# A change to a kernel

A Trainium2 kernel in raw Bass. Each change is traced through the code before it is run; then its result is given, and at the end why.

## The inputs

From the reference program:

~~~python
kernel_name = 'mk_decoder_postln_d1_seqx_r4_9ef18f'
~~~

The reference program's inputs, by name, type and shape:

~~~text
x: float32 [16, 128, 256]
ctx_1024: float32 [16, 128, 256]
L0_attn_wq_lin: float32 [256, 256]
L0_attn_bq_lin: float32 [256]
L0_attn_wk_lin: float32 [256, 256]
L0_attn_bk_lin: float32 [256]
L0_attn_wv_lin: float32 [256, 256]
L0_attn_bv_lin: float32 [256]
L0_attn_wq_loc: float32 [256, 256]
L0_attn_bq_loc: float32 [256]
L0_attn_wk_loc: float32 [256, 256]
L0_attn_bk_loc: float32 [256]
L0_attn_wv_loc: float32 [256, 256]
L0_attn_bv_loc: float32 [256]
L0_attn_wo: float32 [256, 256]
L0_attn_bo: float32 [256]
L0_attn_wg1: float32 [768, 256]
L0_attn_bg1: float32 [256]
L0_attn_wg2: float32 [256, 256]
L0_attn_bg2: float32 [256]
L0_attn_rel_bias: float32 [129, 16]
L0_attn_ln_g: float32 [256]
L0_attn_ln_b: float32 [256]
L0_xattn_Wq: float32 [256, 256]
L0_xattn_Wk: float32 [256, 256]
L0_xattn_Wv: float32 [256, 256]
L0_xattn_Wo: float32 [256, 256]
L0_ffn_router_weight: float32 [32, 256]
L0_ffn_router_bias: float32 [32]
L0_ffn_gate_w: float32 [32, 128, 256]
L0_ffn_up_w: float32 [32, 128, 256]
L0_ffn_down_w: float32 [32, 256, 128]
L0_ffn_shared_gate_w: float32 [256, 256]
L0_ffn_shared_up_w: float32 [256, 256]
L0_ffn_shared_down_w: float32 [256, 256]
~~~

## The kernel

This version passes the check below. Parts that the changes do not touch are left out, as marked.

~~~python
from contextlib import ExitStack
import concourse.bass as bass
import numpy as np
from concourse import mybir
F32 = mybir.dt.float32
F16 = mybir.dt.float16
BF16 = mybir.dt.bfloat16
ALU = mybir.AluOpType
ACT = mybir.ActivationFunctionType
AX_X = mybir.AxisListType.X
U32 = mybir.dt.uint32
P = 128
D = 256
KT = D // P
NB = 16
# ... lines 16 to 25 left out
EI = 128
EW = 6 * EI
PIECES = ((0, 1, 2), (3, 4))
NCH = NB // 2
FIRST_SH = 17
# ... lines 31 to 43 left out
NEG = -1e30
# ... lines 45 to 51 left out
C_SG, C_SU, C_SD = 1024, 1280, 1536
# ... lines 53 to 55 left out
FRONT_WORDS = 28 * D + 4 * VROW
# ... lines 57 to 63 left out
W_PIECES = [(0, c * WCHUNK, WCHUNK) for c in (*FIRST_PIECES, *range(NPROJ, W1COLS // WCHUNK))] + [(1, c, 228) for c in range(0, W2COLS, 228)]
# ... lines 65 to 68 left out
def wait(eng, sem, value):
    if not isinstance(value, int) or value > 0:
        eng.wait_ge(sem, value)
def live(n, count=NB):
# ... lines 73 to 75 left out
def unrolled(lag, step, count=NB):
    for i in range(count + lag):
        step(i, i % 2, i // 2)
class Turns:
    def __init__(self, orders, lags, reads, emptied, counts={}, every={}):
        self.orders, self.lags, self.reads, self.emptied, self.counts, self.every = orders, lags, reads, emptied, counts, every
    def wait(self, pe, use, n):
        i = n + self.lags[use]
        for order in self.orders:
            k = order.index(use) if use in order else 0
            while use in order and i + k // len(order) >= 0:
                k -= 1
                prev = order[k % len(order)]
                tile = i + k // len(order) - self.lags[prev]
                each = self.every.get(prev, 1)
                if 0 <= tile < self.counts.get(prev, NB) and (tile + 1) % each == 0:
                    pe.wait_ge(self.emptied[prev], self.reads.get(prev, 1) * (tile + 1) // each)
                    break
def decoder_kernel(nc, x, ctx_t, wcat, vecs, rowvecs, rel_bias, consts, masks, experts, rbias_d, out):
    es = ExitStack()
    with es:
        def sb(name, shape, dt=F32, st=es):
            return st.enter_context(nc.sbuf_tensor(name, shape, dt))
        stage_sems = []
        def sem(name):
            stage_sems.append(nc.alloc_semaphore(name=name))
            return stage_sems[-1]
        banks = [es.enter_context(nc.psum_tensor(f"bank{i}", [P, 512], F32)) for i in range(8)]
# ... lines 104 to 118 left out
        front = sb("front", [P, FRONT_WORDS], F16)
# ... lines 120 to 142 left out
        front_filled = {u: sem(f"xps_{u}") for u in ("XT", "XPQ", "XPK", "XPV")}
        front_emptied = {u: sem(f"xrd_{u}") for u in ("XT", "XPQ", "XPK", "XPV")}
# ... lines 145 to 158 left out
        with ExitStack() as st:
# ... lines 160 to 221 left out
            LAGS = {"PJ3": 3, "P0": 4, "PJ4": 2, "P1": 4, "KV0": 4, "KV1": 4, "PJ1": 3, "TT": 5, "WO": 7, "S0": 3, "S1": 3, "S2": 3,
                    "S3": 3, "Z2": 6, "P2": 4, "PJ2": 2, "PJ5": 2, "T": 0, "P3": 4, "Z1": 5, "NUM": 4}
            ORDERS = [["PJ4", "S3"],
# ... lines 225 to 255 left out
            with nc.Block() as block:
                @block.sync
                def _(sp):
                    def piece(c):
                        t, col, width = W_PIECES[c]
# ... lines 261 to 290 left out
                def _(pool):
# ... lines 292 to 304 left out
                    def low_part(c):
                        t, col, width = W_PIECES[c]
# ... lines 307 to 426 left out
                def _(act):
                    def high_part(c):
                        t, col, width = W_PIECES[c]
                        act.wait_ge(w_in[c % WB], 16 * (c // WB + 1))
                        act.activation(w_parts[0][t][:, :, col:col + width], wst[:, c % WB, :, 0:width], ACT.Copy).then_inc(w_hi_done, 1)
                    for c in range(3):
                        t, col, width = W_PIECES[c]
# ... lines 434 to 482 left out
                    def exps(n, g):
                        if live(n):
                            act.wait_ge(sc_part[g], (GH - 1) * (n + 1))
                            act.wait_ge(sc_rd[g], n + 1)
                            for j in range(GH):
                                done = act.activation(sc[:, g, j], sc[:, g, j], ACT.Exp, bias=mn[:, n % 2, g, j:j + 1], scale=-1.0)
# ... lines 489 to 602 left out
                def _(dve):
                    def low_part(c):
                        t, col, width = W_PIECES[c]
# ... lines 606 to 674 left out
                    def maxes(n, g):
                        if live(n):
# ... lines 677 to 680 left out
                            for j in range(GH):
                                dve.tensor_tensor_reduce(
                                    out=sc[:, g, j], in0=sc_bank[g][:, j * P:(j + 1) * P], in1=rel[:, g, j],
                                    scale=-1.0, scalar=-NEG, op0=ALU.add, op1=ALU.min, accum_out=mn[:, n % 2, g, j:j + 1]
# ... lines 685 to 743 left out
                            dve.scalar_tensor_tensor(xk_lo[:, n, :, b], front_room["XPK"][:, 0:D].rearrange("p (k t) -> p k t", k=KT), par[:, b:b + 1],
                                                     xk_hi[:, n, :, b], ALU.mult, ALU.subtract).then_inc(front_emptied["XPK"], 1)
# ... lines 746 to 786 left out
                def _(pe):
# ... lines 788 to 790 left out
                    def scores(n):
                        if live(n):
# ... lines 793 to 797 left out
                            for m in range(KT):
                                for t, (qq, kk) in enumerate(((q_hi, k_hi), (q_hi, k_lo), (q_lo, k_hi))):
                                    for j in range(NG):
                                        r = slice(32 * j, 32 * j + 32)
                                        done = pe.matmul(sc_bank[j][:, m * 2 * P:(m + 1) * 2 * P], qq[r, s, m],
# ... lines 803 to 887 left out
                    def gate1(n):
                        if live(n):
# ... lines 890 to 894 left out
                            for m in range(KT):
                                t = 0
                                for w, hp in ((w_hi, 0), (w_lo, 0), (w_hi, 1)):
                                    for k in range(6):
                                        part = (lwT_hi, lwT_lo)[hp][:, s, k] if k < 4 else hT[:, n, hp, k - 4]
                                        col = C_WG1 + (k // 2) * D + m * P
# ... lines 901 to 947 left out
                    W, C = (w2_hi, w2_lo), (c_hi, c_lo)
# ... lines 949 to 1007 left out
        c.sem, c.banks, c.x_rows, c.y_rows = sem, banks, x_rows, y_rows
        c.xs, c.xT, c.w_hi, c.w_lo = xs, hT, w2_hi, w2_lo
# ... lines 1010 to 1015 left out
        c.front_filled, c.front_emptied, c.front = front_filled, front_emptied, front
# ... lines 1017 to 1019 left out
        c.count = sb("count", [P, NE])
        c.pad_block, c.padded = pad_block, padded
        c.scattered = [sem(f"scattered{k}") for k in range(RR)]
        c.fill_row, c.fill_r, c.filled = sb("fill_row", [P, NE], U32), sem("fill_r"), [sem(f"filled{k}") for k in range(PAD_GROUPS)]
# ... lines 1024 to 1026 left out
def chain(eng, sem, per, n):
    done = [0]
    def link(instruction):
        done[0] += 1
        instruction.then_inc(sem, 1)
        eng.wait_ge(sem, per * n + done[0])
        assert done[0] <= per
# ... lines 1034 to 1036 left out
def cross_attention(nc, c, ctx_t, experts, consts, rbias_d, out):
    sem, banks, xs, w_hi, w_lo, ident, par, neghalf = c.sem, c.banks, c.xs, c.w_hi, c.w_lo, c.ident, c.par, c.neghalf
# ... lines 1039 to 1041 left out
    x1, x1T, cst, c_hi, c_lo = c.x1, c.x1T, c.cst, c.c_hi, c.c_lo
    xq_hi, xq_lo, xk_hi, xk_lo, xv, xv_heads = c.xq_hi, c.xq_lo, c.xk_hi, c.xk_lo, c.xv, c.xv_heads
    shared = c
# ... lines 1045 to 1053 stand in the diff
        xmv = s2("xmv", [P, 2, 2])
        xvar = s2("xvar", [P, 2, 1])
        xrstd = s2("xrstd", [P, 2, 1])
        xshift = s2("xshift", [P, 2, 1])
# ... lines 1058 to 1081 stand in the diff
            return room[u][:, 0:D].rearrange("p (k t) -> p k t", k=KT)
        def of_heads(u):
            return room[u][:, 0:D].rearrange("p (h d) -> p h d", h=NH)
# ... lines 1085 to 1127 left out
        with ExitStack() as until_tiles:
            def s2u(name, shape, dt=F32):
                return until_tiles.enter_context(nc.sbuf_tensor(name, shape, dt))
# ... lines 1131 to 1135 left out
        layer = expert_layer(nc, c, st, consts, out)
# ... lines 1137 to 1143 left out
        def pad_rows(eng, kind, first, end):
            eng.wait_ge(shared.fill_r, 1)
            eng.wait_ge(shared.padded, 32)
            _, rows = nc.values_load_multi_w_load_instructions(
                shared.fill_row[0:1, first:end], engines=[kind], min_val=0, max_val=NE * CAP - P,
                skip_runtime_bounds_check_because="an expert's rows start at a multiple of CAP and are at most CAP - P")
            for e, v in enumerate(rows, first):
                eng.dma_start(shared.x_rows[bass.ds(v, P), :].rearrange("(a b) w -> a (b w)", a=PAD_PARTS),
                              shared.pad_block.rearrange("(a b) w -> a (b w)", a=PAD_PARTS)).then_inc(shared.filled[e * PAD_GROUPS // NE], 16)
        with nc.Block() as block:
            @block.sync
            def _(sp):
# ... lines 1156 to 1163 left out
                def spread_rows(n):
                    if live(n):
                        q = n % RR
                        sp.wait_ge(xhl_lo, n + 1)
                        wait(sp, shared.scattered[q], 16 * TOPK * (n // RR))
                        sp.dma_start(rows4[:, q, :, 0:D], xhl[:, n % 4].bitcast(U32).rearrange("p s d -> p (s d)").unsqueeze(1).to_broadcast([P, TOPK, D])
                                     ).then_inc(spread[q], 16)
                for i in range(NB + 7):
                    context(i + 1)
                    spread_rows(i - 7)
# ... lines 1174 to 1180 stand in the diff
                for t, v in ((gsum[:, :, NGRP:], PAD), (grep[:], PAD), (cand[:, :, NE:], PAD), (crep[:], PAD)):
                    pool.memset(t, v).then_inc(ones_set, 1)
                def c_low(n):
                    if FRONT <= n < NB:
                        pool.wait_ge(chi_r, n + 1)
                        wait(pool, filled["XPK"], n - 1)
                        wait(pool, filled["XPV"], n - 1)
                        pool.tensor_tensor(c_lo[:, n % 2], cst[:, n % 2], c_hi[:, n % 2], ALU.subtract).then_inc(clo_r, 1)
                def we_low(n):
                    if live(n):
                        k = 0
                        for j, piece in enumerate(PIECES[k]):
                            pool.wait_ge(we_hi_done[k], len(PIECES[k]) * n + j + 1)
                            pool.tensor_tensor(pair(shared.we_lo, piece, n), arrived(piece), pair(shared.we_hi, piece, n), ALU.subtract
                                               ).then_inc(we_lo_done[k], 1)
                def pow_(n):
                    if live(n):
# ... lines 1198 to 1200 left out
                        pool.tensor_scalar(xvar[:, s], xmv[:, s, 1:2], LN_EPS, None, ALU.add).then_inc(xln_var, 1)
# ... lines 1202 to 1204 left out
                        pool.tensor_scalar(xshift[:, s], xmv[:, s, 0:1], xrstd[:, s], -1.0, ALU.mult, ALU.mult).then_inc(xln_shift, 1)
                def xhl_low(n):
                    if live(n):
                        pool.wait_ge(xhl_hi, n + 1)
                        pool.tensor_tensor(xhl[:, n % 4, 1], xs[:, n], xhl[:, n % 4, 0], ALU.subtract).then_inc(xhl_lo, 1)
# ... lines 1210 to 1233 left out
            def _(act):
# ... lines 1235 to 1266 left out
                def minT_(n):
                    if live(n):
# ... lines 1269 to 1271 left out
                        act.activation(minT[:], room["MT"][:].bitcast(BF16)[:, 0:P], ACT.Copy).then_inc(emptied["MT"], 1)
                def exps(n, g):
                    if live(n):
                        act.wait_ge(xscT_ps[g], n + 1)
                        wait(act, xpv_ps, 4 * n - 2 + 2 * (g // 2))
                        act.activation(pT[:, g], scT_bank[g][:].rearrange("p (h q) -> p h q", h=GH), ACT.Exp, scale=-1.0).then_inc(xp_r[g], 1)
                def oT_(n):
                    if live(n):
                        act.wait_ge(xpv_ps, 4 * (n + 1))
                        wait(act, xo_ps, n)
                        act.activation(oT[:], room["OT"][:], ACT.Copy).then_inc(emptied["OT"], 1)
                def aT_high(n):
                    if live(n):
                        act.wait_ge(filled["XT2"], n + 1)
                        wait(act, filled["XWO"], n - 1)
                        act.activation(aT[:, n % 2, 0], features("XT2"), ACT.Copy).then_inc(aThi_r, 1)
                def x2(n):
                    if live(n):
                        s = n % 2
                        act.wait_ge(xln_shift, n + 1)
                        act.activation(xs[:, n], room["XWO"][:, 0:D], ACT.Identity, scale=xrstd[:, s], bias=xshift[:, s]).then_inc(x2_ready, 1)
                def xhl_high(n):
                    if live(n):
                        act.wait_ge(x2_ready, n + 1)
                        wait(act, filled["TX"], n - 3)
                        wait(act, spread[(n - 4) % RR], 16 * ((n - 4) // RR + 1))
                        act.activation(xhl[:, n % 4, 0], xs[:, n], ACT.Copy).then_inc(xhl_hi, 1)
                def x2T_(n):
                    if live(n):
                        act.wait_ge(filled["TX"], n + 1)
                        act.activation(shared.xT[:, n], flipped("TX"), ACT.Copy).then_inc(emptied["TX"], 1)
                def logits_exp(n):
                    if live(n):
# ... lines 1305 to 1332 stand in the diff
                    exps(i - 3, 0)
                    exps(i - 3, 1)
                    exps(i - 3, 2)
# ... lines 1336 to 1343 stand in the diff
                dve.wait_ge(rc_in, 64)
                dve.wait_ge(ones_set, 4)
                dve.tensor_copy(shared.count[:], shared.first[:]).then_inc(count_set, 1)
# ... lines 1347 to 1352 left out
                def min_parts(n):
                    if live(n):
# ... lines 1355 to 1359 left out
                        dve.tensor_tensor(min_hl[:, :, GH:2 * GH], mnx[:, n % 2], min_hl[:, :, 0:GH], ALU.subtract).then_inc(min_lo_r, 1)
                def xk_low(n):
                    if FRONT <= n < NB:
                        wait(dve, xscT_ps[NG - 1], n - 1)
                        dve.wait_ge(xkhi_r, 2 * (n + 1))
                        for b in range(2):
                            dve.scalar_tensor_tensor(xk_lo[:, n % 2, :, b], features("XPK"), par[:, b:b + 1], xk_hi[:, n % 2, :, b],
                                                     ALU.mult, ALU.subtract).then_inc(emptied["XPK"], 1)
                def xq_low(n):
                    if FRONT <= n < NB:
                        dve.wait_ge(xqhi_r, n + 1)
                        dve.scalar_tensor_tensor(xq_lo[:, n % 2], features("XPQ"), -QK_SCALE, xq_hi[:, n % 2], ALU.mult, ALU.subtract
                                                 ).then_inc(emptied["XPQ"], 1)
                def x1T_low(n):
                    if FRONT_X <= n < NB:
                        dve.wait_ge(x1hi_r, n + 1)
                        dve.tensor_tensor(x1T[:, n % 2, 1], features("XT"), x1T[:, n % 2, 0], ALU.subtract).then_inc(emptied["XT"], 1)
# ... lines 1377 to 1379 left out
                        dve.tensor_tensor(aT[:, n % 2, 1], features("XT2"), aT[:, n % 2, 0], ALU.subtract).then_inc(emptied["XT2"], 1)
# ... lines 1381 to 1398 left out
                def st(n):
                    if live(n):
                        s = n % 2
                        dve.wait_ge(filled["XWO"], n + 1)
                        wait(dve, xln_mv, n - 1)
                        dve.bn_stats(xstats[:, s], room["XWO"][:, 0:D]).then_inc(xln_stat, 1)
                        dve.wait_ge(xln_stat, n + 1)
                        wait(dve, x2_ready, n - 1)
                        dve.bn_aggr(xmv[:, s], xstats[:, s]).then_inc(xln_mv, 1)
# ... lines 1408 to 1452 left out
                def weights(n):
                    if pair_done(n):
                        link = chain(dve, weight_step, WEIGHT_STEPS, n // 2)
                        dve.wait_ge(mask_step, MASK_STEPS * (n // 2 + 1))
                        link(dve.scalar_tensor_tensor(wraw[:], cout[:, :, 0:NE], TAKEN, score[:], ALU.is_equal, ALU.mult))
                        link(dve.tensor_reduce(wsum[:], wraw[:], AX_X, ALU.add))
                        link(dve.tensor_scalar(wsum[:], wsum[:], 1e-20, None, ALU.add))
                        link(dve.reciprocal(winv[:], wsum[:]))
                        link(dve.scalar_tensor_tensor(wt[:], wraw[:], ROUTE_SCALE, winv[:].unsqueeze(2).to_broadcast([P, 2, NE]), ALU.mult, ALU.mult))
                def places(n):
                    if pair_done(n):
                        link = chain(dve, place_step, PLACE_STEPS, n // 2)
                        dve.wait_ge(filled["CN"], n // 2 + 1)
                        link(dve.tensor_tensor(slots[:], room["CN"][:, 0:2 * NE].rearrange("p (s e) -> p s e", s=2),
                                               shared.count[:].unsqueeze(1).to_broadcast([P, 2, NE]), ALU.add))
                        dve.tensor_tensor(shared.count[:], room["CN"][:, 2 * NE:3 * NE], shared.count[:], ALU.add).then_inc(emptied["CN"], 1)
                        link(dve.tensor_tensor(ykey[:], slots[:], selc[:], ALU.mult))
                        dve.wait_ge(emptied["CN"], n // 2 + 1)
                def slots_(n):
                    if pair_done(n):
# ... lines 1473 to 1476 left out
                        dve.tensor_scalar(slot_ix[:, n - 1:n + 1], y8[:, :, 0:TOPK], -1.0, None, ALU.add).then_inc(slot_step, 1)
                        for b in (n - 1, n):
                            wait(dve, shared.scattered[b % RR], 16 * TOPK * (b // RR))
                            dve.tensor_copy(rows4[:, b % RR, :, D:D + 1], dest_f[:, b].unsqueeze(2)).then_inc(slot_step, 1)
                def payload(n):
                    if pair_done(n):
# ... lines 1483 to 1485 left out
                        dve.wait_ge(pay_step, start + 1)
                        dve.tensor_tensor(wpick[:], wpick[:], wt[:].unsqueeze(2).to_broadcast([P, 2, TOPK, NE]), ALU.mult).then_inc(pay_step, 1)
# ... lines 1488 to 1510 stand in the diff
                    mins(i - 3, 3)
# ... lines 1512 to 1517 stand in the diff
                    weights(i - 7)
                    places(i - 7)
# ... lines 1520 to 1525 stand in the diff
                    groups(i - 6)
# ... lines 1527 to 1533 stand in the diff
                        layer.count_tiles(dve)
                    if i == NB + 8:
                        layer.add_up_tiles(dve)
                    if i == NB + 9:
                        layer.tables(dve)
                layer.on_vector(dve)
            @block.tensor
            def _(pe):
                pe.wait_ge(shared.front_set, 4)
                pe.wait_ge(rc_in, 64)
                pe.wait_ge(shared.id16_r, 1)
                pe.wait_ge(shared.idb_r, 3 + GH)
                W = (w_hi, w_lo)
                C = (c_hi, c_lo)
                def products(u, lhs, rhs, tiles, width, first=True):
                    for m in range(tiles):
                        t = 0
                        for x_, y_ in ((0, 0), (0, 1), (1, 0)):
                            for k in range(KT):
                                last = pe.matmul(room[u][:, m * width:(m + 1) * width], lhs(x_, k, m), rhs(y_, k, m),
                                                 start=first and t == 0, stop=t == 5)
                                t += 1
                    last.then_inc(filled[u], 1)
                def flip(u, source):
                    for part in range(2):
                        for k in range(KT):
                            last = pe.transpose(flipped(u)[:, part, k], source[:, part, k * P:(k + 1) * P], shared.ident16[:])
                    last.then_inc(filled[u], 1)
                def x1_T(n):
                    if FRONT_X <= n < NB:
                        wait_turn(pe, "XT", n)
# ... lines 1565 to 1583 left out
                def scores(n, groups):
                    if live(n):
# ... lines 1586 to 1590 left out
                        for m in range(KT):
                            for t, (qq, kk) in enumerate(PRODUCTS):
                                for j in groups:
                                    r = slice(32 * j, 32 * j + 32)
                                    done = pe.matmul(sc_bank[j][:, m * 2 * P:(m + 1) * 2 * P], qq[r, s, m],
                                                     kk[r, s, m].rearrange("p b t -> p (b t)"), start=t == 0, stop=t == 2)
                                    if m == KT - 1 and t == 2:
                                        done.then_inc(xsc_ps[j], 1)
# ... lines 1599 to 1603 left out
                def scores_T(n, groups):
                    if live(n):
# ... lines 1606 to 1609 left out
                        for m in range(KT):
                            for b in range(2):
                                at = slice((2 * m + b) * P, (2 * m + b + 1) * P)
                                for t, (qq, kk) in enumerate(PRODUCTS):
# ... lines 1614 to 1616 left out
                                for j in groups:
                                    r = slice(32 * j, 32 * j + 32)
                                    done = pe.matmul(scT_bank[j][:, at], pick_min[r, 2 * m + b], minT[r], start=False, stop=True)
                                    if m == KT - 1 and b == 1:
                                        done.then_inc(xscT_ps[j], 1)
                def weighted(n, g, m):
                    if live(n):
                        if m == 0:
                            pe.wait_ge(xp_r[g], n + 1)
                            pe.wait_ge(xp_r[g + 1], n + 1)
# ... lines 1627 to 1632 stand in the diff
                            last = pe.matmul(room["OT"][VW * k:VW * (k + 1), r * P:(r + 1) * P],
                                             xv[:, n % 2, (4 * r + k) * (HD + 1):(4 * r + k) * (HD + 1) + VW], pT[:, j, 2 * m + b],
                                             start=True, stop=True)
                        last.then_inc(xpv_ps, 1)
                def heads_back(n):
                    if live(n):
                        pe.wait_ge(emptied["OT"], n + 1)
                        wait(pe, xpv_rd, n)
                        for r in range(4):
                            last = pe.transpose(o_bank[:, r * P:(r + 1) * P], oT[:, r * P:(r + 1) * P], ident[:])
                        last.then_inc(xo_ps, 1)
# ... lines 1644 to 1649 stand in the diff
                        last.then_inc(filled["XT2"], 1)
                def out_proj(n):
                    if live(n):
                        wait_turn(pe, "XWO", n)
                        pe.wait_ge(emptied["XT2"], n + 1)
                        pe.matmul(room["XWO"][:, 0:D], ident[:], xs[:, n], start=True, stop=False)
                        products("XWO", lambda s, k, m: aT[:, n % 2, s, k], lambda s, k, m: W[s][:, k, C_XO:C_XO + D], 1, D, first=False)
                def x2_T(n):
                    if live(n):
                        wait_turn(pe, "TX", n)
                        pe.wait_ge(xhl_lo, n + 1)
                        flip("TX", xhl[:, n % 4])
                def logits(n):
                    if live(n):
                        wait_turn(pe, "LG", n)
                        pe.wait_ge(emptied["TX"], n + 1)
                        t = 0
                        for x_, y_ in ((0, 0), (0, 1), (1, 0)):
                            for k in range(KT):
                                last = pe.matmul(room["LG"][:, 0:NE], shared.xT[:, n, x_, k], W[y_][:, k, C_RT:C_RT + NE], start=t == 0, stop=t == 5)
                                t += 1
                        last.then_inc(filled["LG"], 1)
                def counts(n):
                    if pair_done(n):
                        wait_turn(pe, "CN", n)
                        pe.wait_ge(mask_step, MASK_STEPS * (n // 2 + 1))
                        CN = room["CN"]
                        for at, parts in ((0, ((shared.tri16, 0),)), (NE, ((shared.tri16, 1), (shared.ones16, 0))), (2 * NE, ((shared.ones16, 0), (shared.ones16, 1)))):
# ... lines 1678 to 1701 stand in the diff
                    k_proj(i - 2)
                    weighted(i - 4, 0, 0)
# ... lines 1704 to 1712 left out
                    counts(i - 7)
                    scores_T(i - 3, (0, 1))
# ... lines 1715 to 1725 stand in the diff
                    pe.wait_ge(we_lo_done[k], len(PIECES[k]) * NB)
                layer.on_tensor(pe, lambda bank: bank is room["SD"] and pe.wait_ge(emptied["SD"], NCH))
def expert_layer(nc, c, st, consts, out):
    sem, banks, xs, W, ident, neghalf = c.sem, c.banks, c.xs, (c.w_hi, c.w_lo), c.ident, c.neghalf
    E = (c.we_hi, c.we_lo)
    U = 6
# ... lines 1732 to 1740 left out
    def s3(name, shape, dt=F32):
        return st.enter_context(nc.sbuf_tensor(name, shape, dt))
# ... lines 1743 to 1750 left out
    after = s3("after", [P, NE])
# ... lines 1752 to 1758 left out
    with ExitStack() as before_tail:
        def s3t(name, shape, dt=F32):
            return before_tail.enter_context(nc.sbuf_tensor(name, shape, dt))
# ... lines 1762 to 1790 left out
    GT_BANK = [b[:].bitcast(F16)[:, 0:2 * D].rearrange("p (s k t) -> p s k t", s=2, k=KT) for b in banks[5:8]]
    TR_BANK = [b[:, D:D + P] for b in banks[5:8]]
    GU_BANK, DN_BANK = banks[0:3], banks[3:5]
# ... lines 1794 to 1796 left out
    ix_r = sem("ix_r")
# ... lines 1798 to 1804 left out
    def on_sync(sp, read_up_to, pad_rows):
        for q in range(RR):
            sp.wait_ge(c.scattered[q], 16 * TOPK * len(range(q, NB, RR)))
        sp.wait_ge(c.padded, 32)
        rows = [e * CAP for e in range(NE)]
        for n in range(NT):
            if n in LATE_PADS:
                pad_rows(*LATE_PADS[n])
            if n < NE and n % (NE // PAD_GROUPS) == 0:
                sp.wait_ge(c.filled[n * PAD_GROUPS // NE], 16 * NE // PAD_GROUPS)
            if n == NE:
                sp.wait_ge(tab_ready, 2)
            if n >= NE and n % REGS == 0:
                _, rows = nc.values_load_multi_w_load_instructions(
                    tile_row[0:1, n - NE:n - NE + REGS], engines=[mybir.EngineType.SP], min_val=0, max_val=NE * CAP,
                    skip_runtime_bounds_check_because="the table's rows are at most NE * CAP")
            if n < G:
                read_up_to((4 * RW * (n + 1) - 1) // (2 * 2 * KT * P))
            if by_expert(n - G):
                sp.wait_ge(yo_r, n - G + 1)
            elif by_table(n - G):
                sp.wait_ge(eh_r, n - G + 1)
                sp.wait_ge(ix_r, n - G + 1)
            sp.dma_start(xg[:, n % G], c.x_rows[bass.ds(rows[n % REGS] if n >= NE else rows[n], P), :]).then_inc(gathered[n % G], 16)
        for q in range(YO):
            sp.wait_ge(stored[q], 16 * len(range(q, NT, YO)))
        for n in range(NB):
            wait(sp, ya_r, n - YS + 1)
            wait(sp, yb_r, n - YS + 1)
            sp.dma_start(yg[:, n % YS], c.y_rows[n * P * TOPK:(n + 1) * P * TOPK, :].rearrange("(p k) d -> p (k d)", k=TOPK)
                         ).then_inc(y_in[n % YS], 16)
        for p in range(4):
# ... lines 1837 to 1844 stand in the diff
            n = i
            if live(n):
                pool.wait_ge(y_in[n % YS], 16 * (n // YS + 1))
                wait(pool, ysum_ps, n - 1)
                pool.tensor_tensor(ya[:, n % 2], yg[:, n % YS, 0:D], yg[:, n % YS, D:2 * D], ALU.add).then_inc(ya_r, 1)
# ... lines 1850 to 1855 left out
    def on_scalar(act):
        def tile(i, s, h):
            n = i - L_GT
            if live(n, NT):
# ... lines 1860 to 1863 left out
                act.activation(gT[:, n % U], GT_BANK[n % len(GT_BANK)], ACT.Copy).then_inc(gt_r, 1)
            for n in due(i, L_HI):
                wait(act, dn_ps, n - U + 1)
                if by_expert(n):
                    act.wait_ge(eh_r, n + 1)
                    act.activation(eh_hi[:, n % U], eh[:, n % U], ACT.Copy).then_inc(ehhi_r, 1)
                else:
                    act.wait_ge(tr_ps, n - NE + 1)
                    act.wait_ge(gt_ps, min(n + L_TR + 1, NT))
                    act.activation(eh_hi[:, n % U], TR_BANK[(n + L_TR) % len(TR_BANK)], ACT.Copy).then_inc(ehhi_r, 1)
# ... lines 1874 to 1917 left out
    def on_vector(dve):
# ... lines 1919 to 1952 left out
        def final(i, p, h):
# ... lines 1954 to 1959 left out
            if live(n):
# ... lines 1961 to 1969 left out
                dve.tensor_scalar(fvar[:, q], fmv[:, n % 4, 1:2], LN_EPS, None, ALU.add).then_inc(f_var, 1)
            n = i - 2
            if live(n):
                dve.wait_ge(f_rstd, n + 1)
                wait(dve, fin_r, n - 3)
                dve.tensor_scalar(fshift[:, n % 4], fmv[:, n % 4, 0:1], frstd[:, n % 4], -1.0, ALU.mult, ALU.mult).then_inc(fshift_r, 1)
        unrolled(2, final)
    def on_tensor(pe, shared_done):
        def products(o, lhs, rhs, tiles, width):
            for m in range(tiles):
                t = 0
                for x_, y_ in ((0, 0), (0, 1), (1, 0)):
                    for k in range(KT):
                        done = pe.matmul(o[:, m * width:(m + 1) * width], lhs(x_, k, m), rhs(y_, k, m),
                                         start=t == 0, stop=t == 5)
                        t += 1
            return done
        owners = [e * EI for e in range(NE)]
        def tile(i, s, h):
# ... lines 1989 to 1992 left out
            if live(n, NT):
                if n == NE:
                    pe.wait_ge(tab_ready, 2)
                if n >= NE and n % REGS == 0:
                    _, values = nc.values_load_multi_w_load_instructions(
                        tile_e[0:1, n - NE:n - NE + REGS], engines=[mybir.EngineType.PE], min_val=0, max_val=(NE - 1) * EI,
                        skip_runtime_bounds_check_because="the table's values are at most (NE - 1) * EI")
# ... lines 2000 to 2005 stand in the diff
                             ).then_inc(gu_ps, 1)
                else:
                    t = 0
                    for x_, y_ in ((0, 0), (1, 0), (0, 1)):
                        for k in range(KT):
                            done = pe.matmul(GU_BANK[n % len(GU_BANK)][:, 0:2 * EI].rearrange("p (m w) -> p m w", m=2), gT[:, n % U, x_, k],
                                             E[y_][k][:, :, bass.ds(e, EI)], start=t == 0, stop=t == 5)
                            t += 1
                    done.then_inc(gu_ps, 1)
            wait(pe, gt_r, min(i - len(GT_BANK) + 1, NT))
# ... lines 2016 to 2019 left out
                pe.wait_ge(eh_r, n + 1)
                pe.transpose(TR_BANK[i % len(TR_BANK)], eh[:, n % U], ident[:]).then_inc(tr_ps, 1)
# ... lines 2022 to 2029 stand in the diff
                                            c.ident16[:])
                done.then_inc(gt_ps, 1)
            for n in due(i, L_DN):
                e = owners[n]
                H = (eh_hi, eh_lo)
# ... lines 2035 to 2038 left out
                for t, (x_, y_) in enumerate(((0, 0), (1, 0), (0, 1))):
                    done = pe.matmul(DN_BANK[n % 2][:, 0:D].rearrange("p (h w) -> p h w", h=2), H[x_][:, n % U], E[y_][KT][:, :, bass.ds(e, EI)],
                                     start=t == 0, stop=t == 2)
                done.then_inc(dn_ps, 1)
# ... lines 2043 to 2050 left out
    layer = Shared()
    layer.on_sync, layer.on_gpsimd, layer.on_scalar, layer.on_vector, layer.on_tensor = on_sync, on_gpsimd, on_scalar, on_vector, on_tensor
    layer.count_tiles, layer.add_up_tiles, layer.tables = count_tiles, add_up_tiles, tables
    return layer
# ... lines 2055 to 2095 left out
~~~

## The check

Each version is built for the chip and then run in the instruction-level simulator with its race detector on. The run must end, and the outputs must be finite and agree with the reference within bounds. A version can fail by a data race, a semaphore race, a deadlock, NaN or inf, wrong values, a read of memory that it has not written, or a refusal by the build. The simulator fills memory that was never written with NaN and refuses most reads of bytes that still belong to an earlier tile. The race detector takes semaphore waits and drains, with what follows from them, as order. Queue order serves between TensorE's matmuls and transposes, except in the row-tile case below; on another engine it does not order a compute instruction's write after an earlier compute instruction's read, whatever the distance. It also counts as data races, when nothing orders them, two engines on one PSUM bank and 32-partition quadrant, reads included; two matmuls from different row tiles of one tiling mode into one bank and quadrant; and two Pool instructions in which different Q7 cores both read or both write the same 16 partitions, the cores being counted from each operand's start partition. A wait on an engine's compute instruction covers its earlier compute instructions. Most reads of SBUF or PSUM bytes last written under another tensor's name are refused, padding included.

## Change 1, to the kernel above

~~~diff
--- before.py
+++ after.py
@@ -1045,9 +1045,9 @@
     with ExitStack() as st:
         def s2(name, shape, dt=F32):
             return st.enter_context(nc.sbuf_tensor(name, shape, dt))
-        shid = c.front[:, 0:4 * D].bitcast(F32).rearrange("p (b k t) -> p b k t", b=2, k=KT)
-        sh_hi = c.front[:, 4 * D:6 * D].rearrange("p (b k t) -> p b k t", b=2, k=KT)
-        sh_lo = c.front[:, 6 * D:8 * D].rearrange("p (b k t) -> p b k t", b=2, k=KT)
+        shid = c.front[:, 0:4 * D].bitcast(F32)
+        sh_hi = c.front[:, 4 * D:6 * D].rearrange("p (k b t) -> p k b t", b=2, k=KT)
+        sh_lo = c.front[:, 6 * D:8 * D].rearrange("p (k b t) -> p k b t", b=2, k=KT)
         mnx = s2("mnx", [P, 2, NG, GH])
         rsx = s2("rsx", [P, 2, NH])
         xstats = s2("xstats", [P, 2, 6])
@@ -1058,24 +1058,24 @@
         o_bank, shared_banks = banks[4], banks[0:4] + banks[5:8]
         o_heads = o_bank[:].rearrange("p (h d) -> p h d", h=NH)
         LAGS = {"XT": 0, "XPQ": 2, "XPK": 2, "XPV": 3, "S0": 3, "S1": 3, "S2": 3, "S3": 3, "MT": 3, "T0": 3, "T1": 3, "T2": 3, "T3": 3,
-                "OT": 4, "XT2": 5, "XWO": 5, "TX": 6, "LG": 6, "CN": 7, "GU0": FIRST_SH, "GU1": FIRST_SH, "SD": FIRST_SH + 1}
+                "OT": 4, "XT2": 5, "XWO": 5, "TX": 6, "LG": 6, "CN": 7, "SD": FIRST_SH + 1}
         ORDERS = [["S0", "TX", "LG", "T0"],
-                  ["S1", "XT2", "T1", "GU1"],
-                  ["S2", "XPV", "T2"],
+                  ["S1", "XT2", "T1"],
+                  ["S2", "XPV", "T2", "SD"],
                   ["S3", "MT", "T3"],
-                  ["OT", "GU0"],
+                  ["OT"],
                   ["XPQ", "CN", "XWO"],
-                  ["XPK", "XT", "SD"]]
+                  ["XPK", "XT"]]
         room = {u: shared_banks[[u in order for order in ORDERS].index(True)] for u in LAGS}
         sc_bank, scT_bank = [room[f"S{g}"] for g in range(NG)], [room[f"T{g}"] for g in range(NG)]
         x2_ready = sem("x2_ready")
         assert all(room[u] is bank for u, bank in (("XPQ", banks[6]), ("XPK", banks[7]), ("XPV", banks[2])))
         filled = {u: c.front_filled[u] if u in c.front_filled else sem(f"xps_{u}") for u in LAGS}
         emptied = {u: x2_ready if u == "XWO" else c.front_emptied[u] if u in c.front_emptied else sem(f"xrd_{u}") for u in LAGS}
-        wait_turn = Turns(ORDERS, LAGS, {"XPK": 2, "GU0": 2, "GU1": 2}, emptied, {"GU0": NCH, "GU1": NCH, "SD": NCH}, {"CN": 2}).wait
+        wait_turn = Turns(ORDERS, LAGS, {"XPK": 2}, emptied, {"SD": NCH}, {"CN": 2}).wait
+        gate_ps, up_ps, tanh_r, gate_rd, up_rd = sem("gate_ps"), sem("up_ps"), sem("tanh_r"), sem("gate_rd"), sem("up_rd")
         shhi_r, shlo_r = sem("shhi_r"), sem("shlo_r")
-        def gate_up(b, j):
-            return room[f"GU{b}"][:, j * D:(j + 1) * D].rearrange("p (k t) -> p k t", k=KT)
+        GATE_BANK, UP_BANK = (room["OT"], room["S1"]), (room["XPK"], room["S3"])
         def flipped(u):
             return room[u][:].bitcast(F16)[:, 0:2 * D].rearrange("p (s k t) -> p s k t", s=2, k=KT)
         def features(u):
@@ -1174,7 +1174,7 @@
                     expert(i - 5, 1)
                     expert(i - 2, 0)
                 pad_rows(sp, mybir.EngineType.SP, 0, 16)
-                layer.on_sync(sp, lambda batch: sp.wait_ge(filled["GU1"], min(batch, NB - 1) // 2 + 1),
+                layer.on_sync(sp, lambda batch: sp.wait_ge(up_ps, min(batch, NB - 1) // 2 + 1),
                               lambda first, end: pad_rows(sp, mybir.EngineType.SP, first, end))
             @block.gpsimd
             def _(pool):
@@ -1305,28 +1305,28 @@
                         act.wait_ge(filled["LG"], n + 1)
                         wait(act, score_step, SCORE_STEPS * (n // 2 - 1) + 1)
                         act.activation(rt_e[:, n % 2], room["LG"][:, 0:NE], ACT.Exp, scale=-1.0).then_inc(emptied["LG"], 1)
-                def sh_gate(n, b):
+                def sh_gate(n):
                     if live(n, NCH):
-                        act.wait_ge(filled[f"GU{b}"], n + 1)
+                        act.wait_ge(gate_ps, n + 1)
                         wait(act, shlo_r, n)
-                        act.activation(shid[:, b], gate_up(b, 0), ACT.Silu).then_inc(emptied[f"GU{b}"], 1)
+                        act.activation(shid, GATE_BANK[n % 2][:], ACT.Tanh, scale=0.5).then_inc(tanh_r, 1)
                 def sh_high(n):
                     if live(n, NCH):
-                        act.wait_ge(emptied["GU0"], 2 * (n + 1))
-                        act.wait_ge(emptied["GU1"], 2 * (n + 1))
+                        act.wait_ge(up_rd, n + 1)
                         wait(act, filled["SD"], n)
-                        act.activation(sh_hi[:], shid[:], ACT.Copy).then_inc(shhi_r, 1)
+                        act.activation(sh_hi[:].rearrange("p k b t -> p (k b t)"), shid, ACT.Copy).then_inc(shhi_r, 1)
                 for i in range(NB + 11):
-                    sh_high(i - FIRST_SH - 1)
                     we_high(i - 4, 0)
                     x2(i - 6)
                     xhl_high(i - 6)
+                    sh_gate(i - FIRST_SH - 1)
                     xk_high(i - 2)
                     xq_high(i - 2)
                     minT_(i - 3)
                     x2T_(i - 6)
                     aT_high(i - 5)
                     logits_exp(i - 6)
+                    sh_high(i - FIRST_SH - 1)
                     xv_(i - 3)
                     c_high(i - 1)
                     we_high(i - 6, 1)
@@ -1336,8 +1336,6 @@
                     exps(i - 3, 3)
                     x1T_high(i)
                     oT_(i - 4)
-                    sh_gate(i - FIRST_SH, 0)
-                    sh_gate(i - FIRST_SH, 1)
                 layer.on_scalar(act)
             @block.vector
             def _(dve):
@@ -1488,23 +1486,28 @@
                         dve.wait_ge(pay_step, start + 2)
                         for s, b in ((0, n - 1), (1, n)):
                             dve.tensor_reduce(rows4[:, b % RR].bitcast(F32)[:, :, D + 1], wpick[:, s], AX_X, ALU.add).then_inc(pay_step, 1)
-                def sh_mult(n, b):
+                def sh_mult(n):
                     if live(n, NCH):
-                        dve.wait_ge(emptied[f"GU{b}"], 2 * n + 1)
-                        dve.tensor_tensor(shid[:, b], gate_up(b, 1), shid[:, b], ALU.mult).then_inc(emptied[f"GU{b}"], 1)
+                        dve.wait_ge(tanh_r, n + 1)
+                        dve.scalar_tensor_tensor(shid, shid, 1.0, GATE_BANK[n % 2][:], ALU.add, ALU.mult).then_inc(gate_rd, 1)
+                        dve.wait_ge(up_ps, n + 1)
+                        dve.wait_ge(gate_rd, n + 1)
+                        dve.scalar_tensor_tensor(shid, shid, 0.5, UP_BANK[n % 2][:], ALU.mult, ALU.mult).then_inc(up_rd, 1)
                 def sh_low(n):
                     if live(n, NCH):
                         dve.wait_ge(shhi_r, n + 1)
                         wait(dve, filled["SD"], n)
-                        dve.tensor_tensor(sh_lo[:], shid[:], sh_hi[:], ALU.subtract).then_inc(shlo_r, 1)
+                        dve.tensor_tensor(sh_lo[:].rearrange("p k b t -> p (k b t)"), shid, sh_hi[:].rearrange("p k b t -> p (k b t)"), ALU.subtract
+                                          ).then_inc(shlo_r, 1)
                 def sh_add(n):
                     if live(n, NCH):
                         dve.wait_ge(filled["SD"], n + 1)
                         dve.tensor_tensor(xs[:, 2 * n:2 * n + 2], room["SD"][:].rearrange("p (b d) -> p b d", b=2), xs[:, 2 * n:2 * n + 2], ALU.add
                                           ).then_inc(emptied["SD"], 1)
                 for i in range(NB + 11):
-                    sh_mult(i - FIRST_SH - 1, 0)
-                    sh_mult(i - FIRST_SH - 1, 1)
+                    late = i > NB + 2
+                    if not late:
+                        sh_mult(i - FIRST_SH - 1)
                     mins(i - 3, 0)
                     mins(i - 3, 1)
                     mins(i - 3, 2)
@@ -1512,6 +1515,8 @@
                     rsx_(i - 5)
                     min_parts(i - 3)
                     ao_(i - 5)
+                    if late:
+                        sh_mult(i - FIRST_SH - 1)
                     xk_low(i - 2)
                     xq_low(i - 2)
                     aT_low(i - 5)
@@ -1520,6 +1525,8 @@
                     if i == NB + 6:
                         dve.tensor_scalar(shared.fill_row[:], shared.count[:], -1.0, None, ALU.add).then_inc(shared.fill_r, 1)
                     sh_low(i - FIRST_SH - 1)
+                    if late:
+                        st(i - 5)
                     slots_(i - 7)
                     payload(i - 7)
                     scores_(i - 6)
@@ -1527,7 +1534,8 @@
                     picks(i - 6)
                     chosen(i - 6)
                     we_low(i - 6)
-                    st(i - 5)
+                    if not late:
+                        st(i - 5)
                     x1T_low(i)
                     sh_add(i - FIRST_SH - 1)
                     if i == NB + 7:
@@ -1627,6 +1635,8 @@
                         if g == 0 and m == 0:
                             pe.wait_ge(emptied["XPV"], n + 1)
                             wait_turn(pe, "OT", n)
+                            if n == FIRST_SH - 3:
+                                pe.wait_ge(gate_rd, 1)
                         r = 2 * m + g // 2
                         for k in range(4):
                             j, b = g + k // 2, k % 2
@@ -1644,6 +1654,8 @@
                 def ao_T(n):
                     if live(n):
                         wait_turn(pe, "XT2", n)
+                        if n == FIRST_SH - 3:
+                            pe.wait_ge(gate_rd, 2)
                         pe.wait_ge(xpv_rd, n + 1)
                         for k in range(KT):
                             last = pe.transpose(features("XT2")[:, k], ao[:, n % 2, k * P:(k + 1) * P], ident[:])
@@ -1678,24 +1690,33 @@
                             for t, (sums, b) in enumerate(parts):
                                 done = pe.matmul(CN[:, at:at + NE], sums[:], selc[:, b], start=t == 0, stop=t == len(parts) - 1)
                         done.then_inc(filled["CN"], 1)
-                def sh_in(n, b):
+                def sh_in(n):
                     if live(n, NCH):
-                        wait_turn(pe, f"GU{b}", n)
-                        for j, col in enumerate((C_SG, C_SU)):
+                        if n % 2 == 0:
+                            pe.wait_ge(emptied["OT"], min(n + FIRST_SH - 3, NB))
+                            pe.wait_ge(emptied["XPK"], 2 * NB)
+                        else:
+                            pe.wait_ge(emptied["T1"], NB)
+                            pe.wait_ge(emptied["T3"], NB)
+                            pe.wait_ge(emptied["XT2"], min(n + FIRST_SH - 4, NB))
+                        wait(pe, gate_rd, n - 1)
+                        wait(pe, up_rd, n - 1)
+                        for bank, col, ps in ((GATE_BANK[n % 2], C_SG, gate_ps), (UP_BANK[n % 2], C_SU, up_ps)):
                             for m in range(KT):
                                 t = 0
                                 for x_, y_ in ((0, 0), (1, 0), (0, 1)):
                                     for k in range(KT):
-                                        done = pe.matmul(gate_up(b, j)[:, m], W[x_][:, k, col + m * P:col + (m + 1) * P], shared.xT[:, 2 * n + b, y_, k],
+                                        done = pe.matmul(bank[:, m * 2 * P:(m + 1) * 2 * P].rearrange("p (b t) -> p b t", b=2),
+                                                         W[x_][:, k, col + m * P:col + (m + 1) * P], shared.xT[:, 2 * n:2 * n + 2, y_, k],
                                                          start=t == 0, stop=t == 5)
                                         t += 1
-                        done.then_inc(filled[f"GU{b}"], 1)
+                            done.then_inc(ps, 1)
                 def sh_out(n):
                     if live(n, NCH):
                         H = (sh_hi, sh_lo)
                         wait_turn(pe, "SD", n)
                         pe.wait_ge(shlo_r, n + 1)
-                        products("SD", lambda s, k, m: H[s][:, m, k], lambda s, k, m: W[s][:, k, C_SD:C_SD + D], 2, D)
+                        products("SD", lambda s, k, m: H[s][:, k, m], lambda s, k, m: W[s][:, k, C_SD:C_SD + D], 2, D)
                 for i in range(NB + 10):
                     scores(i - 3, (0, 1, 2, 3))
                     heads_back(i - 5)
@@ -1715,11 +1736,10 @@
                     scores_T(i - 3, (2, 3))
                     out_proj(i - 5)
                     x1_T(i)
+                    sh_in(i - FIRST_SH)
                     sh_out(i - FIRST_SH - 1)
-                    sh_in(i - FIRST_SH, 0)
-                    sh_in(i - FIRST_SH, 1)
-                for u in ("CN", "LG", "GU0", "GU1"):
-                    pe.wait_ge(emptied[u], {"CN": NB // 2, "LG": NB, "GU0": 2 * NCH, "GU1": 2 * NCH}[u])
+                for done, count in ((emptied["CN"], NB // 2), (emptied["LG"], NB), (gate_rd, NCH), (up_rd, NCH)):
+                    pe.wait_ge(done, count)
                 pe.wait_ge(xpv_rd, NB)
                 for k in range(2):
                     pe.wait_ge(we_hi_done[k], len(PIECES[k]) * NB)
@@ -1837,8 +1857,8 @@
             sp.wait_ge(sent[p], 16 * NB // 4)
     def on_gpsimd(pool):
         for n in range(NT):
+            pool.wait_ge(ix_r, n + 1)
             pool.wait_ge(yo_r, n + 1)
-            pool.wait_ge(ix_r, n + 1)
             pool.indirect_dma_start(c.y_rows, bass.IndirectOffsetOnAxis(ap=ix[:, n % IX], axis=0),
                                     yo[:, n % YO], None, bounds_check=NDEST - 1, oob_is_err=False).then_inc(stored[n % YO], 16)
         def final(i, p, h):
@@ -2000,6 +2020,8 @@
                     owners.extend(values)
                 e = owners[n]
                 pe.wait_ge(gt_r, n + 1)
+                if n < len(GU_BANK):
+                    shared_done(GU_BANK[n])
                 wait(pe, eh_r, n - len(GU_BANK) + 1)
                 if by_expert(n):
                     products(GU_BANK[n % len(GU_BANK)], lambda s_, k, m: E[s_][k][:, m, bass.ds(e, EI)], lambda s_, k, m: gT[:, n % U, s_, k], 2, P
@@ -2022,8 +2044,6 @@
             n = i
             if live(n, NT):
                 pe.wait_ge(gathered[n % G], 16 * (n // G + 1))
-                if n < len(GT_BANK):
-                    shared_done(banks[5 + n])
                 for part in range(2):
                     for k in range(KT):
                         done = pe.transpose(GT_BANK[n % len(GT_BANK)][:, part, k], xg.bitcast(F16)[:, n % G, (part * KT + k) * P:(part * KT + k + 1) * P],
~~~

### Trace

**1. Hunks in order.**
- `shid` becomes flat [P,512] F32. `sh_hi` and `sh_lo` change from (b k t) to (k b t), over the same bytes of `c.front`.
- `LAGS`/`ORDERS`: GU0 and GU1 go, and SD moves to the ring of S2, XPV, T2. New semaphores are `gate_ps`, `up_ps`, `tanh_r`, `gate_rd`, `up_rd`. `GATE_BANK` and `UP_BANK` are added.
- SP: the `read_up_to` wait is now on `up_ps`.
- ACT: `sh_gate` uses Tanh and has lag 18; `sh_high` moves later in the trip.
- DVE: `sh_mult` becomes two fused ops, placed by `late`. `sh_low` is flattened, and `st` moves for late trips.
- PE: `weighted` and `ao_T` gain a wait at n == 14. `sh_in` covers a pair, `sh_out` indexes `k, m`, `sh_in` now precedes `sh_out`, and the final waits change.
- Pool: two waits swap. Expert tensor code: `shared_done` moves from the GT banks to the GU banks.

**2. Banks.** `shared_banks` is banks 0,1,2,3,5,6,7. So OT is bank 5, S1/XT2/T1 bank 1, XPK/XT bank 7, S3/MT/T3 bank 3, and SD bank 2. Even pairs use gate 5 and up 7; odd pairs use gate 1 and up 3.

**3. Arithmetic and layout.** The ops give `(tanh(g/2)+1)*g`, then `*0.5*up`, which is silu(g)·up. The matmul output `bank[:, m*256:(m+1)*256]` viewed as (b t) is [P,2,128], and the moving operand `shared.xT[:, 2*n:2*n+2, y_, k]` is [P,2,128]: N = 256, inside one bank. The flat order m,b,t equals (k b t) of `sh_hi`. In `products("SD", …)`, `H[s][:, k, m]` takes feature tile k and batch m, and writes columns m*256, which `sh_add` reads as (b d). The values agree. Each group opens with `start=t == 0` and finishes before the next opens, so the m=1 clear harms no open sum.

**4. Operand legality.** Each `scalar_tensor_tensor` has one SBUF and one PSUM tensor. The Trainium skill's PSUM page permits at most one PSUM tensor input for VectorE. Outputs are F32 in SBUF, and all start at partition 0.

**5. Is bank 5 free for pair 0?** `sh_in(0)` runs at i=17, after `weighted(13)`. It waits `emptied["OT"]` ≥ 14, met by `oT_(13)`. At i=18 `weighted(14)` overwrites bank 5; its `n == FIRST_SH - 3` wait asks `gate_rd` ≥ 1, and that DVE op itself follows `tanh_r` ≥ 1, so both readers are finished. `weighted(15)` follows at i=19, then `sh_in(2)` waits OT ≥ 16. This is ordered.

**6. Bank 7.** `k_proj(15)` is at i=17, before `sh_in(0)`. The wait is `emptied["XPK"]` ≥ 32, two per block over 16 blocks. The last XT is tile 15; the turn of XPK(14) at i=16 finds XT tile 15 and waits for it. Nothing else writes bank 7 until the expert stage.

**7. Banks 1 and 3.** `sh_in(1)` at i=18 waits T1 ≥ 16, T3 ≥ 16, XT2 ≥ 14. The T semaphores need an incrementer. `exps` increments `xp_r[g]`, whose definition is left out. Yet S0..S3 turns already wait on the T semaphores and `exps` is the visible T reader, so the alias is implied by the ring's working. MT precedes T3 and S1 precedes T1 in their rings, so those reads are covered. `ao_T(14)` at i=19 rewrites bank 1 and waits `gate_rd` ≥ 2, the read of pair 1. `sh_in(3)` at i=20 waits XT2 ≥ 16. For n ≥ 2, `gate_rd` ≥ n-1 and `up_rd` ≥ n-1 cover pair n-2 in the same banks.

**8. SD in bank 2.** SD(0) is at i=18: the ring walk meets T2, tile 15, and waits 16. SD(1) at i=19: T2, XPV and S2 give tile 16, not live, then SD tile 0 gives `emptied["SD"]` ≥ 1. XPV(15) and S2(15) are drained before T2(15) by their own turns. The last is SD(7) at i=25, inside `range(NB + 10)`.

**9. Does the n == 14 wait in `ao_T` close a cycle?** It needs `sh_mult(1)`, DVE trip 19, which is late and hence after `ao_(14)`. `ao_(14)` needs `heads_back(14)`, first on PE's trip 19. Had `sh_mult(1)` needed anything from PE's trip 19 from `ao_T(14)` on, it would hang: it needs `gate_ps` 2 and `up_ps` 2, both from trip 18, and `tanh_r` 2. `sh_gate(1)` on ACT follows `x2(13)`, fed by `st(13)` on DVE trip 18, and waits `shlo_r` 1 from `sh_low(0)`, trip 18. `sh_low(0)` needs `sh_high(0)`, which needs `up_rd` 1 and, before it on ACT, LG and XT2 fills of PE trip 18. `sh_in(1)`, late in PE trip 18, waits on ACT `exps(15, …)`, after `sh_high(0)`, which asks only for pair 0. No cycle.

**10. Moved `st`.** `st(15)` on DVE trip 20 waits `out_proj(15)`. That PE op needs `aT_low(15)` and CN emptied by `places(13)`, both earlier in the DVE trip. `counts(13)` needs the mask steps of block 13, made in trip 19. `logits(14)` needs `x2T_(14)`, from `st(14)` in trip 19. `sh_low(2)`, now before `st(15)`, needs ACT `sh_high(2)` after `logits_exp(14)`, whose score wait is pair 6's first step, DVE trip 19. This holds, as does trip 19, where `st(14)` awaits `out_proj(14)`, ahead of `sh_in(2)`.

**11. `shid`, `sh_hi`, `sh_lo`.** Tanh(n) waits `shlo_r` ≥ n; that subtraction came after `shhi_r` n, so both readers of the old `shid` are done. The second fused op waits `gate_rd` ≥ n+1, needed since the vector page says DRAIN does not make same-engine read-after-write safe. `sh_high` waits `up_rd` ≥ n+1 and `filled["SD"]` ≥ n; the PE had waited for `shlo_r` n, so `sh_low(n-1)` has read the old `sh_hi` as well.

**12. Inputs and reuse of `xT`.** `sh_in(7)` at i=24 needs block 15, flipped at i=21 and waited by `logits`. For `sh_in(0)`, blocks 0 and 1 are long done. `read_up_to` waits `up_ps` ≥ batch//2+1; the up matmuls come last, so the gate reads are covered too. The last value is 8, reached at n=7.

**13. Handover to experts.** PE ends with `gate_rd` 8 and `up_rd` 8, clearing banks 1, 3, 5, 7. LG 16 clears bank 0, CN and the earlier `x2_ready` chain bank 6, `xpv_rd` bank 4. SD's last read in bank 2 is awaited by `shared_done(GU_BANK[2])` before tile 2's products; `banks[2]` is the same object as `room["SD"]`. `sh_add(7)` at DVE trip 25 needs nothing from the expert PE code.

**14. Rest.** Pool's swap keeps both waits before the DMA. Semaphores: four removed, five added; the full total is in unseen lines. No printed use of `gate_up` or GU remains.

**15. Weighing.** No fault stands. The riskiest access is `ao_T(14)` into bank 1 after pair 1's gate product, closed by `pe.wait_ge(gate_rd, 2)`. Residual doubt lies in unseen lines and waits formerly obtained through the old order. The forecast is a pass.

Verdict before the run: it passes the check (chance of passing: 82 in 100).

### Result

The version passed the check. It also gave the right result on a Trainium2 chip.

## Why change 1 passed

A near version deadlocked:

~~~text
DeadlockException: Deadlock detected!
simulate(): machine quiescent with 6 timeline(s) still parked — deadlock:
  Core 0: PE waits for DVE, DVE waits for PE.
  Core 0: PE is stuck at I-18012 (EventSemaphore, just before kernel.py:1669): xrd_CN (Sem160) is 6 and must be >= 7. DVE I-13295 (TensorTensor, kernel.py:1466) would add 1, but comes 11 instructions after I-13276, where DVE is stuck; 1 more instruction would add to it.
  Core 0: DVE is stuck at I-13276 (EventSemaphore, just before kernel.py:1402): xps_XWO (Sem142) is 15 and must be >= 16. PE I-18019 (Matmult, kernel.py:1563) would add 1, but comes 7 instructions after I-18012, where PE is stuck.
[cut]
~~~

From that version to this one:

~~~diff
--- before.py
+++ after.py
@@ -1521,13 +1521,11 @@
                     xq_low(i - 2)
                     aT_low(i - 5)
-                    if late:
-                        sh_low(i - FIRST_SH - 1)
-                        st(i - 5)
                     weights(i - 7)
                     places(i - 7)
                     if i == NB + 6:
                         dve.tensor_scalar(shared.fill_row[:], shared.count[:], -1.0, None, ALU.add).then_inc(shared.fill_r, 1)
-                    if not late:
-                        sh_low(i - FIRST_SH - 1)
+                    sh_low(i - FIRST_SH - 1)
+                    if late:
+                        st(i - 5)
                     slots_(i - 7)
                     payload(i - 7)
~~~

The tightest place is DVE trip i = 20, where `st(15)` waits for `filled["XWO"]` to reach 16. That increment comes from PE `out_proj(15)`, whose `wait_turn(pe, "XWO", n)` walks the ring `["XPQ", "CN", "XWO"]`. `counts(13)` used the bank earlier in that trip, and (13 + 1) % 2 == 0, so PE needs `emptied["CN"]` ≥ 7. The seventh increment is made by `places(13)`, in the same DVE trip.

This version issues `places(i - 7)` before `if late: st(i - 5)`, so the count reaches 7 first. The near version had `st(i - 5)` ahead of `places(i - 7)` in late trips. Its message shows exactly this ring: PE at `xrd_CN` 6, needing 7; DVE at `xps_XWO` 15, needing 16; each increment lies behind the other's wait.

In trip 19, `counts(12)` is no pair end, so `out_proj(14)` needs no new CN count. `sh_low` also moved; what it does alone ahead of `places` was not run.

The rule, from the code and the message: a wait on an in-order stream must not precede the instruction that the other engine needs in order to meet it. The chip gave the right result too.

The trace in hindsight. Step 10 decided it: `out_proj(15)` needs "CN emptied by `places(13)`, both earlier in the DVE trip". That is the pair the near message names. Step 7 rested partly on a guess: the definition of `xp_r` is left out, and the T semaphores' incrementer was taken from "implied by the ring's working". Step 14 left the semaphore total open. The pass settles that the build accepts the total and that the T waits are met. Step 15 called `ao_T(14)` the riskiest access; the near run shows the place of `st` was at least as delicate.

To carry over. When a wait-bearing step such as `st` moves within one engine's trip, take the last trips by number: find which instruction of the other engine meets the wait, follow its bank-turn wait, including the ones that fall only on every second tile, and confirm that the increment it needs is issued before the moved step.
